# A change to a kernel

A Trainium2 kernel in Tile. Each change is traced through the code before it is run; then its result is given, and at the end why.

## The inputs

From the reference program:

~~~python
kernel_name = 'mk_prb_d2_jaxref_r8_b16a71'
~~~

The reference program's inputs, by name, type and shape:

~~~text
L0_attn_x: float32 [16, 256, 256]
L0_attn_w_qkv: float32 [768, 256]
L0_attn_w_swiglu: float32 [2048, 256]
L0_attn_w_out: float32 [256, 1024]
L0_ffn_gate_w: float32 [256, 32]
L0_ffn_e_bias: float32 [32]
L0_ffn_Wu: float32 [32, 256, 128]
L0_ffn_Wd: float32 [32, 128, 256]
L0_ffn_Wsu: float32 [256, 512]
L0_ffn_Wsd: float32 [512, 256]
L1_attn_Wq_w: float32 [256, 256]
L1_attn_Wq_b: float32 [256]
L1_attn_Wo_w: float32 [256, 256]
L1_attn_Wo_b: float32 [256]
L1_attn_rms_w: float32 [256]
L1_ffn_gate_w: float32 [8, 256]
L1_ffn_gate_b: float32 [8]
L1_ffn_w1: bfloat16 [8, 176, 256]
L1_ffn_w2: bfloat16 [8, 256, 176]
L1_ffn_w3: bfloat16 [8, 176, 256]
L1_ffn_sw1: bfloat16 [176, 256]
L1_ffn_sw2: bfloat16 [256, 176]
L1_ffn_sw3: bfloat16 [176, 256]
~~~

## The kernel

This version passes the check below. Parts that the changes do not touch are left out, as marked.

~~~python
from contextlib import ExitStack
import concourse.bass as bass
import concourse.tile as tile
from concourse import mybir
from concourse._compat import with_exitstack
F32 = mybir.dt.float32
I32 = mybir.dt.int32
BF16 = mybir.dt.bfloat16
F32R = mybir.dt.float32r
U32 = mybir.dt.uint32
AF = mybir.ActivationFunctionType
ALU = mybir.AluOpType
AX = mybir.AxisListType
PSUM = bass.MemoryType.PSUM
P = 128
D = 256
KC = D // P
B, S = 16, 256
T = B * S
GT = 512
NG = T // GT
TT = GT // P
F0 = 1024
NF0 = F0 // P
E0, I0 = 32, 128
NGR, TOPG, TOPK0 = 4, 2, 4
SI = 512
NSI = SI // P
H, DK = 16, 16
HW = 32
HC = H * HW // P
# ... lines 32 to 34 left out
ET = 256
ES = ET // P
MT = (T * TOPK0 + E0 * (ET - 1)) // ET
LN_EPS = 1e-5
RMS_EPS = 1.1920929e-07
NEG = -1e30
RB = T // ET
C_ID, C_TRI, C_ONE, C_MASK = 0, 128, 256, 384
C_COS, C_SIN, C_QS, C_LT, C_IOTA = 512, 544, 576, 578, 594
C_ROW, C_HALF, C_NHALF, C_QM, C_EBASE, C_TOK = 626, 627, 628, 629, 630, 662
C_END = C_TOK + T // P
# ... lines 46 to 72 left out
E = mybir.EngineType
class Weave:
    HOP = 0.2
    def __init__(self, room):
        self.free = {r: [(0.0, i) for i in range(n)] for r, n in room.items()}
        self.clock = {}
        self.events = {}
        self.ready = []
        self.parked = {}
        self.left = 0
    def add(self, gen, key, pace=0.0, begin=0.0):
        self.left += 1
        self.advance([key, pace, begin, None, gen, {}])
    def advance(self, s):
        s[3] = next(s[4], None)
        if s[3] is None:
            self.left -= 1
        else:
            self.park(s)
    def park(self, s):
        for e in s[3][2].get("need", ()):
            if e not in self.events:
                self.parked.setdefault(e, []).append(s)
                return
            s[2] = max(s[2], self.events[e])
        self.ready.append(s)
    def happen(self, e, t):
        self.events[e] = t
        for s in self.parked.pop(e, ()):
            self.park(s)
# ... lines 103 to 105 left out
        get = list(o.get("get", ()))
# ... lines 107 to 122 left out
    def behind(self, s, r, t, first):
        return r in first and s[0] > first[r][0] and t >= first[r][1]
# ... lines 125 to 161 left out
def step(eng, cost, **o):
    return eng, cost, o
# ... lines 164 to 170 left out
):
    nc = tc.nc
    def in_groups(ap):
        return ap.rearrange("(g t p) d -> g p t d", p=P, t=TT)
    def kc_rows(ap):
        return ap.rearrange("(k p) n -> p k n", p=P)
    const = ctx.enter_context(tc.tile_pool(name="const", bufs=1))
    wres = ctx.enter_context(tc.tile_pool(name="wres", bufs=1))
    work = ctx.enter_context(tc.tile_pool(name="work", bufs=2))
    ps = ctx.enter_context(tc.tile_pool(name="ps", bufs=1, space=PSUM))
    dram = ctx.enter_context(tc.tile_pool(name="dram", bufs=1, space=bass.MemoryType.DRAM))
    BIG, MID, BANKS, TWO = 14, 13, 4, 2
    w = Weave(
        dict(
            big=BIG, mid=MID, s=BANKS, f=TWO, up=1, o=1, res=3, pT=2, aT0=1, aT1=1,
            unit=1, xr=3, w=3, mt=2, wc=4, rt=1, pp=2, rt1=1, chunk=4, cb=3, mix1=2,
            at0=1, at1=1,
        )
    )
    def big(shape, name, dtype=F32):
        return work.tile(shape, dtype, tag="big", name=name, bufs=BIG)
    def mid(shape, name, dtype=F32):
        return work.tile(shape, dtype, tag="mid", name=name, bufs=MID)
    quad = ps.tile([P, BANKS, GT], F32, name="quad")
    def bank(shape, i=0):
        n = shape[1] if len(shape) == 2 else shape[1] * shape[2]
        ap = quad[: shape[0], w.ids["s"][i], :n]
        return ap if len(shape) == 2 else ap.rearrange("p (a b) -> p a b", a=shape[1])
    def pair(shape, name):
        return ps.tile(shape, F32, tag="f", name=name, bufs=TWO)
    def either(shape, name):
        if "f" in w.got:
            return pair(shape, name), "f"
        return bank(shape), "s"
    def few(shape, name, dtype=F32, bufs=2):
        return work.tile(shape, dtype, tag=name, name=name, bufs=bufs)
    cst = const.tile([P, C_END], F32, name="cst")
    ident = cst[:, C_ID : C_ID + P]
    tri = cst[:, C_TRI : C_TRI + P]
    ones = cst[:, C_ONE : C_ONE + P]
    nhalf = cst[:, C_NHALF : C_NHALF + 1]
    g0_t = const.tile([P, KC, E0], F32, name="g0")
    eb_t = const.tile([P, E0], F32, name="eb")
    tri_b = const.tile([P, P], BF16, name="tri_b")
    ones_b = const.tile([P, P], BF16, name="ones_b")
    ident_b = const.tile([P, P], BF16, name="ident_b")
    mask_b = const.tile([P, 3 * P], BF16, name="mask_b")
    pairs = const.tile([P, NG * TT * TOPK0, 2], I32, name="pairs")
    slots = const.tile([P, NG * TT * TOPK0], U32, name="slots")
    wq_t = const.tile([P, KC, D + E1], F32, name="wq")
    wo_t = const.tile([P, HC, D], F32, name="wo")
    bq_t = const.tile([P, D], F32, name="bq")
    bo_t = const.tile([P, KC], F32, name="bo")
    rw_t = const.tile([P, KC], F32, name="rw")
    gb_t = const.tile([P, E1], F32, name="gb")
    wqkvsu_t = wres.tile([P, KC, 3 * D + SI], F32, tag="wA", name="wqkvsu")
    wsw_t = wres.tile([P, KC, 2 * F0], F32, tag="wB", name="wsw")
    wdn_t = wres.tile([P, NF0 + NSI, D], F32, tag="wC", name="wdn")
    w3_t = wres.tile([P, KC, NF1 * P], F32R, tag="w3", name="w3")
    late = {}
    vones = [const.tile([P, 2, H, HW], F32, name=f"vones{i}") for i in range(2)]
    turned = [const.tile([P, 2, H, HW], F32, name=f"turned{i}") for i in range(2)]
    rows_d = dram.tile([T, D], F32, name="rows_d")
    res_d = dram.tile([T, D], F32, name="res_d")
    mid_d = dram.tile([T, D], F32, name="mid_d")
    xg, og, rdg, resg, midg = (in_groups(a) for a in (x, out, rows_d, res_d, mid_d))
    y_sorted = dram.tile([MT * ET, D], F32, name="y_sorted")
    ysr = y_sorted.rearrange("(m s p) d -> m p s d", p=P, s=ES)
    perm = dram.tile([E0 * T, 2], I32, name="perm")
    wudr = wud.rearrange("(e p) n -> e p n", p=P)
    def load(name, lat, dst, src, eng=None):
        return name, lat, dst, src, eng
    def loads(items):
        for name, lat, dst, src, eng in items:
            yield step("POOL" if eng else "SP", 0.8 if eng else 0.15, lat=lat, aside=True, gives=[name])
            (eng or nc.sync).dma_start(dst, src)
    def matmul_k(ps_ap, lhs, rhs):
        for k in range(KC):
            nc.tensor.matmul(ps_ap, lhsT=lhs(k), rhs=rhs(k), start=(k == 0), stop=(k == KC - 1))
    def one_hot(fi, n, name):
        m = fi.shape[1]
        oh = mid([P, m, n], name)
        nc.vector.tensor_tensor(
            oh,
            cst[:, C_IOTA : C_IOTA + n].unsqueeze(1).to_broadcast([P, m, n]),
            fi.unsqueeze(2).to_broadcast([P, m, n]),
            ALU.is_equal,
        )
        return oh
    xs, xns, xnTs, rss = {}, {}, {}, {}
    def norms(xt, key, need=lambda t: []):
# ... lines 262 to 294 left out
    at_u = few([P, NG * TT * TOPK0], "at_u", U32, bufs=1)
    count = few([P, E0], "count", BF16, bufs=1)
    scattered = []
    def fetch(g):
        yield step("SP", 0.1, get=["big"], lat=3.0, gives=[("x", g)])
        xs[g] = big([P, TT, D], "x")
        nc.sync.dma_start(xs[g], xg[g])
    def prep(g):
        yield step("DVE", 0.0, get=["pp"], need=[("x", g), "cst"])
        xt = xs[g]
        yield from norms(xt, g)
        xn = xns[g]
        yield step("SP", 0.1, aside=True, lat=2.5, gives=[("rows", g)])
        nc.sync.dma_start(rdg[g], xn)
        for k in range(KC):
            yield step("PE", 0.9, get=["s"] + (["big"] if k == 0 else []))
            if k == 0:
                xnT = xnTs[g] = big([P, KC, GT], "xnT")
            tp = bank([P, TT, P])
            for t in range(TT):
                nc.tensor.transpose(tp[:, t, :], xn[:, t, k * P : (k + 1) * P], ident)
            flat = tp.rearrange("p t n -> p (t n)")
            if k % 2:
                yield step("ACT", 0.6, put=["s"], gives=[("xnT", g)])
                nc.scalar.copy(xnT[:, k, :], flat)
            else:
                yield step("DVE", 0.7, put=["s"])
                nc.vector.tensor_copy(xnT[:, k, :], flat)
        for t in range(TT):
            last = t == TT - 1
            yield step("POOL", 0.8, put=["big", "pp"] if last else [])
            nc.gpsimd.tensor_tensor(xt[:, t, :], xt[:, t, :], xn[:, t, :], ALU.add)
        yield step("SP", 0.1, lat=2.5, put=["big"], gives=[("res", g)])
        nc.sync.dma_start(resg[g], xt)
    def route(g):
        yield step("PE", 3.0, get=["s", "rt"], need=[("xnT", g), "gate0"])
        xnT = xnTs[g]
        lg = bank([P, TT, E0])
        for t in range(TT):
            matmul_k(
# ... lines 335 to 338 left out
        nc.scalar.activation(sc, lg, AF.Exp, scale=-1.0)
# ... lines 340 to 356 left out
        four = [P, TT, NGR, NGR]
# ... lines 358 to 380 left out
        for t in range(TT):
            yield step("DVE", 0.35)
            nc.vector.max(m8[:, t, :], sfc[:, t, :])
            nc.vector.max_index(i8[:, t, :], m8[:, t, :], sfc[:, t, :])
        yield step("DVE", 0.9, get=["mid"])
        nc.vector.tensor_copy(fi.rearrange("p (t k) -> p t k", k=TOPK0), i8[:, :, :TOPK0])
        oh = one_hot(fi, E0, "oh")
        oh4 = oh.rearrange("p (t k) n -> p t k n", k=TOPK0)
        yield step("DVE", 0.8)
        sel = few([P, TT, E0], "r0sel", bufs=1)
        nc.vector.tensor_reduce(sel, oh4.rearrange("p t k n -> p t n k"), AX.X, ALU.add)
        yield step("DVE", 0.5)
        selb = few([P, TT, E0], "selb", BF16)
        nc.vector.tensor_copy(selb, sel)
        yield step("PE", 1.4, get=["s"], need=[("count", g - 1)] if g else [])
        rk = bank([P, TT, E0])
        for t in range(TT):
            before = [count] + [selb[:, i, :] for i in range(t)]
            nc.tensor.matmul(rk[:, t, :], lhsT=tri_b, rhs=selb[:, t, :], start=True, stop=False)
            for i, b in enumerate(before):
                nc.tensor.matmul(rk[:, t, :], lhsT=ones_b, rhs=b, start=False, stop=i == t)
        yield step("DVE", 0.3, put=["s"])
        at = few([P, TT, E0], "at", bufs=1)
        ebase = cst[:, C_EBASE : C_EBASE + E0].unsqueeze(1).to_broadcast([P, TT, E0])
        nc.vector.tensor_tensor(at, rk, ebase, ALU.add)
        yield step("DVE", 0.6, gives=[("count", g)])
        for t in range(TT):
            nc.vector.tensor_tensor(count, count, selb[:, t, :], ALU.add)
        four = [P, TT, TOPK0, E0]
        yield step("DVE", 0.8, get=["mid"])
        oa = mid([P, TT * TOPK0, E0], "oa")
        oa4 = oa.rearrange("p (t k) n -> p t k n", k=TOPK0)
        nc.vector.tensor_tensor(oa4, oh4, at.unsqueeze(2).to_broadcast(four), ALU.mult)
        yield step("DVE", 1.0, put=["mid"])
        pl = few([P, n], "pl")
        nc.vector.tensor_reduce(pl, oa, AX.X, ALU.add)
        nc.vector.tensor_copy(at_u[:, g * n : (g + 1) * n], pl)
        yield step("DVE", 0.8)
        nc.vector.tensor_tensor(oh4, oh4, sc.unsqueeze(2).to_broadcast(four), ALU.mult)
        yield step("DVE", 0.8, put=["mid"])
        wk = few([P, n], "wk")
        nc.vector.tensor_reduce(wk, oh, AX.X, ALU.add)
        yield step("DVE", 0.8, put=["rt"], gives=[("at", g)])
        wk3 = wk.rearrange("p (t k) -> p t k", k=TOPK0)
# ... lines 425 to 435 left out
    def spread(g):
        n = TT * TOPK0
        for i in range(n):
            yield step("POOL", 1.2, need=[("at", g)], gives=[("spread", g)] if i == n - 1 else [])
            c = g * n + i
            ins = nc.gpsimd.indirect_dma_start(
                out=perm,
                out_offset=bass.IndirectOffsetOnAxis(ap=at_u[:, c : c + 1], axis=0),
                in_=pairs[:, c, :],
                in_offset=None,
            ).ins
            if scattered:
                tc.declare_no_dep(ins, group="places", reason="places are distinct")
            tc.add_to_no_dep_group("places", ins)
            scattered.append(ins)
    eid = few([1, P], "eid", I32, bufs=1)
    who = few([P, ES, P], "who", U32, bufs=1)
    share = few([P, ES, P], "share", bufs=1)
    base = few([P, E0], "base", bufs=1)
    def place():
        yield step("PE", 0.3, get=["s"], need=[("count", NG - 1)])
        tot = bank([P, E0])
        nc.tensor.matmul(tot, lhsT=ones_b, rhs=count, start=True, stop=True)
        yield step("DVE", 0.5, put=["s"])
        ni = few([P, E0], "ni", I32, bufs=1)
        nc.vector.tensor_scalar(ni, tot, float(ET - 1), None, ALU.add)
        nc.vector.tensor_scalar(ni, ni, ET.bit_length() - 1, None, ALU.arith_shift_right)
        tiles = few([P, E0], "tiles", bufs=1)
        nc.vector.tensor_copy(tiles, ni)
# ... lines 465 to 477 left out
        nc.vector.tensor_scalar(past, end, row, None, ALU.is_le)
        ecol = few([P, 1], "ecol", bufs=1)
        nc.vector.tensor_reduce(ecol, past, AX.X, ALU.add)
        nc.vector.tensor_scalar(ecol, ecol, float(E0 - 1), None, ALU.min)
        yield step("PE", 0.4, get=["s"], aside=True)
        erow = bank([1, P])
        nc.tensor.matmul(erow, lhsT=ecol, rhs=ident, start=True, stop=True)
        yield step("DVE", 1.1)
        own = few([P, E0], "own", bufs=1)
        nc.vector.tensor_scalar(own, cst[:, C_IOTA : C_IOTA + E0], ecol, None, ALU.is_equal)
        nc.vector.tensor_tensor(own, own, base, ALU.mult)
        blk = few([P, 1], "blk", bufs=1)
        nc.vector.tensor_reduce(blk, own, AX.X, ALU.add)
        nc.vector.tensor_tensor(blk, row, blk, ALU.subtract)
        nc.vector.scalar_tensor_tensor(blk, ecol, float(RB), blk, ALU.mult, ALU.add)
        nc.vector.tensor_scalar(blk, blk, float(E0 * RB - 1), None, ALU.min)
        blk_u = few([P, 1], "blku", U32, bufs=1)
        nc.vector.tensor_copy(blk_u, blk)
        yield step("DVE", 0.2, put=["s"], gives=["eid"])
        nc.vector.tensor_copy(eid, erow)
        yield step("POOL", 1.3, lat=3.0, get=["mid"], need=[("spread", g) for g in range(NG)])
        who_i = mid([P, ET, 2], "who_i", I32)
        ins = nc.gpsimd.indirect_dma_start(
            out=who_i.rearrange("p n o -> p (n o)"),
            out_offset=None,
            in_=perm.rearrange("(b n) o -> b (n o)", n=ET),
            in_offset=bass.IndirectOffsetOnAxis(ap=blk_u, axis=0),
        ).ins
        for s in scattered:
            tc.add_manual_dep(
                ins,
                s.name,
                mybir.DependencyInfo(mybir.DependencyClass.Sync, mybir.DependencyReason.DATA),
                reason="the tokens have landed",
            )
        yield step("DVE", 0.8, get=["mid"], put=["mid"])
        who_f = mid([P, 2, ET], "who_f")
        nc.vector.tensor_copy(who_f[:, 0, :], who_i[:, :, 0])
        nc.vector.tensor_copy(who_f[:, 1, :], who_i.bitcast(F32)[:, :, 1])
        yield step("PE", 0.9, get=["s"], put=["mid"])
        wt = bank([P, 2 * ES, P])
        for i in range(2 * ES):
            nc.tensor.transpose(
                wt[:, i, :], who_f[:, i // ES, i % ES * P : (i % ES + 1) * P], ident
            )
        yield step("DVE", 0.4, gives=["who"])
        nc.vector.tensor_copy(who, wt[:, :ES, :])
        yield step("DVE", 0.4, put=["s"], gives=["share"])
        nc.vector.tensor_copy(share, wt[:, ES:, :])
        yield step("DVE", 0.3)
        nc.vector.tensor_scalar(base, base, float(ET), None, ALU.mult)
# ... lines 529 to 532 left out
        for g in range(NG):
# ... lines 534 to 542 left out
            off = few([P, TT * TOPK0], "off")
            nc.vector.tensor_reduce(off, oh, AX.X, ALU.add)
            nc.vector.tensor_tensor(pl, pl, off, ALU.add)
            nc.vector.tensor_copy(slots[:, g * n : (g + 1) * n], pl)
    wc_ring = work.tile([P, 4, 2 * D], F32, tag="aT", name="wc_ring", bufs=1)
    e1_ring = big([P, 4, D], "e1_ring")
    w.free["big"].pop()
    w_ring = work.tile([P, 3, 2 * I0 + D], F32, tag="pT", name="w_ring", bufs=2)
    xr_ring = work.tile([P, 3, ES * D], F32, tag="pT", name="xr_ring", bufs=2)
    w.free["pT"].clear()
    def fetch_w(m):
        yield step("SP", 1.5, get=["w"], need=["eid"], lat=2.5, gives=[("w", m)])
        v = nc.sync.value_load(eid[0:1, m : m + 1], min_val=0, max_val=E0 - 1)
        nc.sync.dma_start(w_ring[:, m % 3, :], wudr[v])
    def fetch_x(m):
        for i in range(ES):
            yield step(
                "POOL", 1.1, get=["xr"] if i == 0 else [], lat=2.5,
                need=["who"] + [("rows", g) for g in range(NG)],
                gives=[("xr", m)] if i == ES - 1 else [],
            )
            nc.gpsimd.indirect_dma_start(
                out=xr_ring[:, m % 3, i * D : (i + 1) * D],
                out_offset=None,
                in_=rows_d,
                in_offset=bass.IndirectOffsetOnAxis(ap=who[:, i, m : m + 1], axis=0),
            )
    tiles_done = []
    def expert_tile(m):
        yield step("PE", 0.9, get=["s"], need=[("xr", m)], put=["xr"])
        tp = bank([P, KC, ET])
        for k in range(KC):
            for i in range(ES):
                c = i * D + k * P
                nc.tensor.transpose(
                    tp[:, k, i * P : (i + 1) * P], xr_ring[:, m % 3, c : c + P], ident
                )
        yield step("DVE", 0.7, put=["s"], get=["mid"])
        xT = mid([P, KC, ET], "xTr")
        nc.vector.tensor_copy(xT, tp)
        yield step("PE", 0.9, get=["s"], put=["mid"], need=[("w", m)])
        wt = w_ring[:, m % 3, :]
        u = bank([P, ET])
        matmul_k(u, lambda k: wt[:, k * I0 : (k + 1) * I0], lambda k: xT[:, k, :])
        yield step("ACT", 0.4, put=["s"], get=["mid"])
        a = mid([P, ET], "ra")
        nc.scalar.activation(a, u, AF.Relu)
        yield step("ACT", 0.4)
        nc.scalar.activation(a, a, AF.Square)
        yield step("PE", 0.9, get=["s"], put=["mid", "w"])
        o = bank([P, ES, D])
        for i in range(ES):
            nc.tensor.matmul(
                o[:, i, :],
                lhsT=a[:, i * P : (i + 1) * P],
                rhs=wt[:, 2 * I0 :],
                start=True,
                stop=True,
            )
        yield step("ACT", 0.8, get=["mid"], put=["s"], need=["share"])
        y = mid([P, ES, D], "ry")
        for i in range(ES):
            nc.scalar.activation(
                y[:, i, :], o[:, i, :], AF.Identity, scale=share[:, i, m : m + 1]
# ... lines 607 to 609 left out
        yield step(
            "SP", 0.1, put=["mid"] + (["pT", "pT"] if all_done else []), lat=2.5,
            gives=["tiles"] if all_done else [],
        )
        nc.sync.dma_start(ysr[m], y)
    def lane(j, n):
        for m in range(j, MT, n):
            yield from expert_tile(m)
    sums_in, over_e, turns = {}, {}, []
    def mix_tile(g, t):
# ... lines 620 to 623 left out
        lhs = lambda k: xnT[:, k, t * P : (t + 1) * P]
# ... lines 625 to 650 left out
        wc = wc_ring[:, turn, :].rearrange("p (a d) -> p a d", a=2)
        nc.scalar.activation(wc[:, 1, :], qk[:, 1, :], AF.Exp, scale=nk)
        yield step("DVE", 0.5, need=[("v", g, t)], put=["s"], aside=True, gives=[("wc", g, t)])
        nc.vector.scalar_tensor_tensor(wc[:, 0, :], v, r, wc[:, 1, :], ALU.mult, ALU.mult)
        yield step("ACT", 0.45, put=["s"])
        e1 = e1_ring[:, turn, :]
        nc.scalar.activation(e1, qk[:, 0, :], AF.Exp, scale=nq)
        sums_in[g, t] = wc_ring[:, turn, :]
        over_e[g, t] = e1
        yield step("ACT", 0.4, put=["mt"], gives=[("e1", g, t)])
        nc.scalar.activation(e1, e1, AF.Identity, bias=cst[:, C_ONE : C_ONE + 1])
    def mix(g, b):
        ts = (2 * b, 2 * b + 1)
        ys = []
        for j, t in enumerate(ts):
            yield step("PE", 0.86 * (j + 1), get=["s"], need=[("wc", g, i) for i in ts[: j + 1]])
            cum = bank([P, 2, D])
            cumf = cum.rearrange("p a d -> p (a d)")
            for i in range(j + 1):
                nc.tensor.matmul(
                    cumf,
                    lhsT=tri if i == j else ones,
                    rhs=sums_in[g, ts[i]],
                    start=(i == 0),
                    stop=(i == j),
                )
# ... lines 677 to 682 left out
            nc.vector.tensor_tensor(den, cum[:, 0, :], den, ALU.mult)
            ys.append(den)
        yield step("PE", 0.9, get=["s"] + ([] if g in yTs else ["big"]))
        if g not in yTs:
            yTs[g] = big([P, KC, GT], "yT")
        tp = bank([P, KC, S])
        for j in range(2):
            for k in range(KC):
                nc.tensor.transpose(
                    tp[:, k, j * P : (j + 1) * P], ys[j][:, k * P : (k + 1) * P], ident
                )
        last = (g, b) == (NG - 1, 1)
        yield step(
            "ACT", 0.6, gives=[("yT", g, b)],
            put=["s", "wc", "wc"] + (["aT0", "big"] if last else []),
        )
        nc.scalar.copy(yTs[g][:, :, b * S : (b + 1) * S], tp)
    n_down = {}
    def into(g, n, pairs):
        done = n_down.get(g, 0)
        n_down[g] = done + 1
        for k in range(KC):
            for i, (lhs, rhs) in enumerate(pairs):
                nc.tensor.matmul(
                    oTs[g][k],
                    lhsT=lhs(k),
                    rhs=rhs,
                    start=(done == 0 and i == 0),
                    stop=(done == n - 1 and i == len(pairs) - 1),
                )
    def opened(g):
        yield step("PE", 0.0, get=["o"], gives=[("o", g)])
        oTs[g] = [ps.tile([P, GT], F32, tag=f"o{k}", name=f"o{k}", bufs=1) for k in range(KC)]
    def down0(g, c, h):
        into(g, NF0 + NSI, [(lambda k: wdn_t[:, c, k * P : (k + 1) * P], h)])
    def gated(g, f):
        yTe = [("yT", g, b) for b in range(GT // S)]
        yield step("PE", 1.72, get=["unit", "f", "f"], need=yTe + [("o", g), "wsw"])
        yT = yTs[g]
        gg = pair([P, GT], "gg")
        matmul_k(
            gg,
# ... lines 725 to 752 left out
    def turn_back(g, r, bias, after):
        sbs = []
        for k in range(KC):
            last = k == KC - 1
            yield step(
                "ACT" if k or bias is not None else "DVE", 0.65, get=["mid"],
                put=["o"] + after if last else [],
            )
            sb = mid([P, GT], "osb")
            if bias is not None:
                nc.scalar.activation(sb, oTs[g][k], AF.Identity, bias=bias[:, k : k + 1])
            elif k:
                nc.scalar.copy(sb, oTs[g][k])
            else:
                nc.vector.tensor_copy(sb, oTs[g][k])
            sbs.append(sb)
        for j in range(TT // 2):
            last = j == TT // 2 - 1
            yield step("PE", 0.9, get=["f|s"], put=["mid", "mid"] if last else [])
            tp, at = either([P, 2, D], "tpo")
            for t in range(2):
                for k in range(KC):
                    c = (2 * j + t) * P
                    nc.tensor.transpose(
                        tp[:, t, k * P : (k + 1) * P], sbs[k][:, c : c + P], ident
                    )
            yield step("DVE", 0.7, put=[at])
            s = slice(2 * j, 2 * j + 2)
            nc.vector.tensor_tensor(r[:, s, :], r[:, s, :], tp, ALU.add)
    def closed(g):
        yield step("SP", 0.1, get=["big"], need=[("res", g), ("dn", g, 5)], lat=2.5)
        r = big([P, TT, D], "r0")
        nc.sync.dma_start(r, resg[g])
        yield step("PE", 0.0, need=[("dn", g, c) for c in range(NF0 + NSI)])
        yield from turn_back(g, r, None, ["big", "big"] + (["aT1"] if g == NG - 1 else []))
        yield step("SP", 0.1, lat=2.5, put=["big"], gives=[("x1", g)])
        nc.sync.dma_start(midg[g], r)
# ... lines 790 to 792 left out
    def late_w1():
        yield step(
            "POOL", 1.0, lat=8.0, need=[("u", NG - 1, f) for f in range(NF0)], gives=["w1"]
        )
        late["w1"] = wres.tile([P, KC, NF1 * P], F32R, tag="wB", name="w1")
        nc.gpsimd.dma_start(late["w1"], kc_rows(w1))
    def late_w2():
        yield step(
            "POOL", 1.0, lat=8.0, need=[("dn", NG - 1, f) for f in range(NF0 + NSI)], gives=["w2"]
        )
        late["w2"] = wres.tile([P, NF1, D], F32R, tag="wC", name="w2")
        nc.gpsimd.dma_start(late["w2"], kc_rows(w2))
    def scaled():
        for k in range(KC):
            yield step("DVE", 0.3, need=["wq", "rms_w"], gives=["wqs"] if k else [])
            nc.vector.tensor_scalar(
                wq_t[:, k, :D], wq_t[:, k, :D], rw_t[:, k : k + 1], None, ALU.mult
            )
    def heads():
        for i in range(2):
            yield step("POOL", 2.0)
            nc.gpsimd.memset(vones[i][:, :, :, DK:], 1.0)
            yield step("POOL", 2.5)
            nc.gpsimd.memset(turned[i], 0.0)
            yield step("POOL", 0.2, gives=["heads"] if i else [])
            nc.gpsimd.memset(turned[i][:, :, :, 0:1], -1.0)
    def combine(g):
        yield step("SP", 0.1, get=["res", "mix1"], need=[("x1", g)], lat=2.5, gives=[("mix1", g)])
        xt = xs[g] = work.tile([P, TT, D], F32, tag="res", name="res", bufs=3)
        nc.sync.dma_start(xt, midg[g])
        for k in range(TOPK0):
            for t in range(TT):
                last = k == TOPK0 - 1
                yield step(
                    "POOL", 1.1, lat=2.5, need=["tiles", ("slots", g)], aside=True,
                    gives=[("y", g, t)] if last else [],
                )
                c = (g * TT + t) * TOPK0 + k
                nc.gpsimd.indirect_dma_start(
                    out=xt[:, t, :],
                    out_offset=None,
                    in_=y_sorted,
                    in_offset=bass.IndirectOffsetOnAxis(ap=slots[:, c : c + 1], axis=0),
                    compute_op=ALU.add,
                )
        yield from norms(xt, NG + g, lambda t: [("y", g, t)])
        xn = xns[NG + g]
        for k in range(KC):
            yield step("PE", 0.9, get=["f|s"] + (["big"] * 3 if k == 0 else []))
            if k == 0:
                xnT = xnTs[NG + g] = big([P, KC, GT], "xnT1")
                hi, lo = halves[g] = [big([P, KC, GT], n, F32R) for n in ("xnhi", "xnlo")]
            tp, at = either([P, TT, P], "tp1")
            for t in range(TT):
                nc.tensor.transpose(tp[:, t, :], xn[:, t, k * P : (k + 1) * P], ident)
            flat = tp.rearrange("p t n -> p (t n)")
            yield step("ACT", 0.6)
            nc.scalar.copy(hi[:, k, :], flat)
            yield step("ACT", 0.6, aside=True)
            nc.scalar.copy(xnT[:, k, :], flat)
            yield step("DVE", 0.7, put=[at], gives=[("n1", g)] if k else [])
            nc.vector.tensor_tensor(lo[:, k, :], flat, hi[:, k, :].bitcast(F32), ALU.subtract)
        for t in range(TT):
            last = t == TT - 1
            yield step("POOL", 0.8, put=["big"] if last else [], gives=[("xr1", g)] if last else [])
            nc.gpsimd.tensor_tensor(xt[:, t, :], xt[:, t, :], xn[:, t, :], ALU.add)
    def route1(g):
        need = [("lg", g, t) for t in range(TT)]
# ... lines 861 to 865 left out
        yield step("ACT", 0.3)
        nc.scalar.activation(e, e, AF.Exp, scale=-1.0)
        yield step("DVE", 0.5)
        nc.vector.tensor_scalar(u, e, 1.0, None, ALU.add)
# ... lines 870 to 910 left out
        nc.vector.tensor_reduce(
            sel, oh.rearrange("p (t k) n -> p t n k", k=k), AX.X, ALU.add
        )
        cw = few([P, TT, E1 + 1], "cw", bufs=1)
        nc.vector.memset(cw, 0.5)
        nc.vector.scalar_tensor_tensor(cw[:, :, :E1], sel, 0.5, sp, ALU.mult, ALU.mult)
        yield step("PE", 1.0, get=["f|s"])
        tp, at = either([E1 + 1, GT], "tpc")
        for t in range(TT):
            nc.tensor.matmul(
                tp[:, t * P : (t + 1) * P], lhsT=cw[:, t, :], rhs=ident, start=True, stop=True
            )
        yield step("DVE", 0.7, get=["mid"], put=[at])
        cwT = mid([E1 + 1, GT], "cwT")
        nc.vector.tensor_copy(cwT, tp)
        yield step("SP", 0.1, lat=2.5, put=["mid", "rt1"], gives=[("rows1", g)])
        rowses[g] = dram.tile([E1 + 1, GT], F32, tag="cwrows", name="cwrows", bufs=2)
        nc.sync.dma_start(rowses[g], cwT)
    cbs = {}
    def weights_of(g, c):
        yield step("SP", 0.3, get=["cb", "mid"], need=[("rows1", g)], lat=2.8, gives=[("cb", g, c)])
        cb = cbs[g, c] = mid([P, GT], "cb")
        f, end = c * P, (c + 1) * P
        while f < end:
            e = min(f // I1, E1)
            to = end if e == E1 else min(end, (e + 1) * I1)
            nc.sync.dma_start(
                cb[f - c * P : to - c * P, :], rowses[g][e, :].partition_broadcast(to - f)
            )
            f = to
    def rows_of(r):
        return slice(HW * r, HW * (r + 1))
    qks = {}
    def room(g):
        yield step("PE", 0.0, get=[f"aT{g % 2}"], need=[("mix1", g)], gives=[("room", g)])
        aTs[g] = (
            wres.tile([P, HC, GT], F32, tag="wA", name="aT")
            if g % 2
            else work.tile([P, HC, GT], F32, tag="aT", name="aT", bufs=1)
        )
        logits[g] = few([P, TT, E1], "lgs")
    def project(g, b):
# ... lines 953 to 997 left out
        nc.vector.tensor_tensor(r3, r3, tmp, ALU.add)
        for two in range(HC // 2):
            yield step("PE", 0.9, get=["f|s"] + (["big", "big"] if two == 0 else []))
            if two == 0:
                kT, qT = qks[g, b] = [big([P, HC, S], n) for n in ("kT", "qT")]
            tp, at = flip(tu, two)
            cs = slice(2 * two, 2 * two + 2)
            yield step("ACT", 0.6, aside=True, gives=[("kT", g, b, two)])
            nc.scalar.copy(kT[:, cs, :], tp)
            yield step("ACT", 0.6, put=[at], gives=[("qT", g, b, two)])
            nc.scalar.activation(qT[:, cs, :], tp, AF.Identity, scale=cst[:, C_QS : C_QS + 1])
    def flip(src, two):
        flat = src.rearrange("p j h w -> p j (h w)")
        tp, at = either([P, 2, S], "tpq")
        for i in range(2):
            c = (2 * two + i) * P
            for j in range(2):
                nc.tensor.transpose(tp[:, i, j * P : (j + 1) * P], flat[:, j, c : c + P], ident)
        return tp, at
    def maxima(g, b, c):
        need = [("kT", g, b, c // 2), ("qT", g, b, c // 2)]
        yield step("PE", 1.65, get=["s"] * 4, need=need)
        kT, qT = qks[g, b]
        for r in range(4):
            nc.tensor.matmul(
                quad[:, r, : 3 * P], lhsT=ident_b, rhs=mask_b, start=True, stop=False
            )
        for i in range(2):
            n = (i + 1) * P
            for r in range(4):
                nc.tensor.matmul(
                    quad[:, r, i * P : i * P + n],
                    lhsT=qT[rows_of(r), c, i * P : (i + 1) * P],
                    rhs=kT[rows_of(r), c, :n],
                    start=False,
                    stop=(i == 1),
                )
        for i in range(2):
            n = (i + 1) * P
            yield step(
                "DVE", 0.6 * (i + 1), put=["s"] * 4 if i else [],
                gives=[("max", g, b, c)] if i else [],
            )
            nc.vector.tensor_reduce(
                turned[b][:, i, c * 4 : c * 4 + 4, 0], quad[:, :, i * P : i * P + n], AX.X, ALU.max
            )
    def shifts(g, b):
        for two in range(HC // 2):
            yield step(
                "PE", 0.9, get=["f|s"], need=[("max", g, b, 2 * two + i) for i in range(2)]
            )
            tp, at = flip(turned[b], two)
            yield step("ACT", 0.6, put=[at], gives=[("mT", g, b, two)])
            nc.scalar.activation(
                qks[g, b][1][:, 2 * two : 2 * two + 2, :], tp, AF.Identity,
                scale=cst[:, C_QM : C_QM + 1],
            )
        yield step("POOL", 0.2)
        nc.gpsimd.memset(turned[b][:, :, :, 0:1], -1.0)
    def weigh(g, b, c):
        yield step("PE", 1.0, get=["s"] * 4, need=[("mT", g, b, c // 2)])
        kT, mT = qks[g, b]
        for i in range(2):
            q, n = (0, 2 * P) if i == 0 else (2 * P, P)
            for r in range(4):
                nc.tensor.matmul(
                    quad[:, r, q : q + n],
                    lhsT=kT[rows_of(r), c, i * P : (i + 1) * P],
                    rhs=mT[rows_of(r), c, i * P :],
                    start=True,
                    stop=True,
                )
        yield step("ACT", 1.5, get=["pT"], put=["s"] * 4)
        pT = work.tile([P, 3, 4, P], F32, tag="pT", name="pT", bufs=2)
        nc.scalar.activation(
            pT.rearrange("p b r n -> p r b n"),
            quad[:, :, : 3 * P].rearrange("p r (b n) -> p r b n", n=P),
            AF.Exp,
        )
        yield step("POOL", 1.1)
        own = pT.rearrange("p b r n -> p b (r n)")[:, 0:3:2, :]
        nc.gpsimd.affine_select(
            own,
            own,
            pattern=[[0, 2], [0, 4], [1, P]],
            base=0,
            channel_multiplier=-1,
            compare_op=ALU.is_ge,
            fill=0.0,
        )
        yield step("PE", 0.95, get=["f|s"], put=["pT"])
        o, at = either([P, S], "po")
        for i in range(2):
            for r in range(4):
                nc.tensor.matmul(
                    o[rows_of(r), i * P :],
                    lhsT=vones[b][:, i, c * 4 + r, :],
                    rhs=pT[:, 2 * i : i + 2, r, :],
                    start=(i == 0),
                    stop=(i == 1),
                )
        yield step("ACT", 0.4, put=[at], gives=[("po", g, b, c)])
        nc.scalar.copy(aTs[g][:, c, b * S : (b + 1) * S], o)
    def shares(g, b):
# ... lines 1102 to 1106 left out
        sums = dram.tile([4, HC, S], F32, tag="sums", name="sums", bufs=2)
# ... lines 1108 to 1118 left out
        over_d = dram.tile([4, HC, S], F32, tag="over", name="over", bufs=2)
# ... lines 1120 to 1127 left out
    WO = 4
    RUSH = 10.0
    def attended(g):
        for i in range(WO):
            yield step(
                "PE", 1.75, need=[("o", NG + g), ("aT", g, 0), ("aT", g, 1), "wo"],
                put=[f"aT{g % 2}"] if i == WO - 1 else [], gives=[("dn1", g, NF1 + i)],
            )
            into(
                NG + g,
                NF1 + WO,
                [(lambda k: wo_t[:, i, k * P : (k + 1) * P], aTs[g][:, i, :])],
            )
    def chunk(g, c):
        hs = []
        yield step("PE", 0.95, get=["chunk", "up", "f"], need=[("n1", g), "w1", "w3", ("o", NG + g)])
        for name in ("w1", "w3"):
            if name == "w3":
                yield step("PE", 0.95, aside=True, get=["f"], put=["up"], gives=[("h3", g, c)])
            w_t = late["w1"] if name == "w1" else w3_t
            h = pair([P, GT], name)
            n = 2 * KC
            for i in range(n):
                nc.tensor.matmul(
                    h,
                    lhsT=w_t[:, i // 2, c * P : (c + 1) * P],
                    rhs=halves[g][i % 2][:, i // 2, :],
                    start=(i == 0),
                    stop=(i == n - 1),
                )
            hs.append(h)
        yield step("ACT", 0.6, get=["mid"], rush=RUSH)
        s = mid([P, GT], "sh")
        nc.scalar.activation(s, hs[0], AF.Tanh, scale=0.5)
        yield step("DVE", 0.7, put=["f"], rush=RUSH)
        nc.vector.scalar_tensor_tensor(s, s, 1.0, hs[0], ALU.add, ALU.mult)
        yield step("DVE", 0.7, put=["f"], need=[("h3", g, c)], rush=RUSH)
        nc.vector.tensor_tensor(s, s, hs[1], ALU.mult)
        yield step("POOL", 1.3, need=[("cb", g, c)], put=["cb", "mid"])
        nc.gpsimd.tensor_tensor(s, s, cbs.pop((g, c)), ALU.mult)
        yield step("ACT", 0.62, get=["mid"])
        hi = mid([P, GT], "hhi", F32R)
        nc.scalar.copy(hi, s)
        yield step("DVE", 0.75, get=["mid"], put=["mid"])
        lo = mid([P, GT], "hlo", F32R)
        nc.vector.tensor_tensor(lo, s, hi.bitcast(F32), ALU.subtract)
        yield step("PE", 0.95, need=["w2"], put=["mid", "mid", "chunk"], gives=[("dn1", g, c)])
        lhs = lambda k: late["w2"][:, c, k * P : (k + 1) * P]
        into(NG + g, NF1 + WO, [(lhs, hi), (lhs, lo)])
    def closed1(g):
        need = [("dn1", g, c) for c in range(NF1 + WO)] + [("xr1", g)]
        yield step("PE", 0.0, need=need, put=["big", "big"])
        yield from turn_back(NG + g, xs[g], bo_t, [])
        yield step("SP", 0.1, lat=2.5, put=["res"])
        nc.sync.dma_start(og[g], xs[g])
# ... lines 1183 to 1295 left out
def kernel(**inputs):
# ... lines 1297 to 1301 left out
    def padded(w):
        return np.concatenate([w, np.zeros((NF1 * P - F1, D), w.dtype)], 0)
# ... lines 1304 to 1308 left out
    def up(w, sw):
        return padded(np.concatenate([a[w].reshape(E1 * I1, D), a[sw]], 0)).T
# ... lines 1311 to 1341 left out
    for name, v in arrays.items():
        v = np.ascontiguousarray(v)
        sent[f"in_{name}"] = v
        args.append(
            nc.dram_tensor(f"in_{name}", v.shape, mybir.dt.from_np(v.dtype), kind="ExternalInput").ap()
        )
    args.append(nc.dram_tensor("out", (T, D), F32, kind="ExternalOutput").ap())
# ... lines 1349 to 1353 left out
~~~

## The check

Each version is built for the chip and then run in the instruction-level simulator with its race detector on. The run must end, and the outputs must be finite and agree with the reference within bounds. A version can fail by a data race, a semaphore race, a deadlock, NaN or inf, wrong values, a read of memory that it has not written, or a refusal by the build. The simulator fills memory that was never written with NaN and refuses most reads of bytes that still belong to an earlier tile. Tile gives a tile its slot at its first write; tiles of one tag take their slots in the order in which the code first writes them, while other ready work may be reordered; a deadlock over slots is found when the kernel is built. The race detector takes semaphore waits and drains, with what follows from them, as order. Queue order serves between TensorE's matmuls and transposes, except in the row-tile case below; on another engine it does not order a compute instruction's write after an earlier compute instruction's read, whatever the distance. It also counts as data races, when nothing orders them, two engines on one PSUM bank and 32-partition quadrant, reads included; two matmuls from different row tiles of one tiling mode into one bank and quadrant; and two Pool instructions in which different Q7 cores both read or both write the same 16 partitions, the cores being counted from each operand's start partition. A wait on an engine's compute instruction covers its earlier compute instructions. Most reads of SBUF or PSUM bytes last written under another tensor's name are refused, padding included.

## Change 1, to the kernel above

~~~diff
--- before.py
+++ after.py
@@ -191,10 +191,10 @@
         return work.tile(shape, dtype, tag="big", name=name, bufs=BIG)
     def mid(shape, name, dtype=F32):
         return work.tile(shape, dtype, tag="mid", name=name, bufs=MID)
-    quad = ps.tile([P, BANKS, GT], F32, name="quad")
+    banks = [ps.tile([P, GT], F32, name=f"bank{i}") for i in range(BANKS)]
     def bank(shape, i=0):
         n = shape[1] if len(shape) == 2 else shape[1] * shape[2]
-        ap = quad[: shape[0], w.ids["s"][i], :n]
+        ap = banks[w.ids["s"][i]][: shape[0], :n]
         return ap if len(shape) == 2 else ap.rearrange("p (a b) -> p a b", a=shape[1])
     def pair(shape, name):
         return ps.tile(shape, F32, tag="f", name=name, bufs=TWO)
@@ -229,6 +229,7 @@
     w3_t = wres.tile([P, KC, NF1 * P], F32R, tag="w3", name="w3")
     late = {}
     vones = [const.tile([P, 2, H, HW], F32, name=f"vones{i}") for i in range(2)]
+    tops = [const.tile([P, H, 3], F32, name=f"tops{i}") for i in range(2)]
     turned = [const.tile([P, 2, H, HW], F32, name=f"turned{i}") for i in range(2)]
     rows_d = dram.tile([T, D], F32, name="rows_d")
     res_d = dram.tile([T, D], F32, name="res_d")
@@ -390,7 +391,7 @@
         sel = few([P, TT, E0], "r0sel", bufs=1)
         nc.vector.tensor_reduce(sel, oh4.rearrange("p t k n -> p t n k"), AX.X, ALU.add)
         yield step("DVE", 0.5)
-        selb = few([P, TT, E0], "selb", BF16)
+        selb = few([P, TT, E0], "selb", BF16, bufs=1)
         nc.vector.tensor_copy(selb, sel)
         yield step("PE", 1.4, get=["s"], need=[("count", g - 1)] if g else [])
         rk = bank([P, TT, E0])
@@ -1018,34 +1019,36 @@
         need = [("kT", g, b, c // 2), ("qT", g, b, c // 2)]
         yield step("PE", 1.65, get=["s"] * 4, need=need)
         kT, qT = qks[g, b]
+        four = [bank([P, 3 * P], r) for r in range(4)]
         for r in range(4):
-            nc.tensor.matmul(
-                quad[:, r, : 3 * P], lhsT=ident_b, rhs=mask_b, start=True, stop=False
-            )
+            nc.tensor.matmul(four[r], lhsT=ident_b, rhs=mask_b, start=True, stop=False)
         for i in range(2):
             n = (i + 1) * P
             for r in range(4):
                 nc.tensor.matmul(
-                    quad[:, r, i * P : i * P + n],
+                    four[r][:, i * P : i * P + n],
                     lhsT=qT[rows_of(r), c, i * P : (i + 1) * P],
                     rhs=kT[rows_of(r), c, :n],
                     start=False,
                     stop=(i == 1),
                 )
-        for i in range(2):
-            n = (i + 1) * P
-            yield step(
-                "DVE", 0.6 * (i + 1), put=["s"] * 4 if i else [],
-                gives=[("max", g, b, c)] if i else [],
-            )
+        for r in range(4):
+            yield step("DVE", 0.55, put=["s"], gives=[("max", g, b, c)] if r == 3 else [])
             nc.vector.tensor_reduce(
-                turned[b][:, i, c * 4 : c * 4 + 4, 0], quad[:, :, i * P : i * P + n], AX.X, ALU.max
+                tops[b][:, c * 4 + r, :],
+                four[r].rearrange("p (i n) -> p i n", n=P),
+                AX.X,
+                ALU.max,
             )
     def shifts(g, b):
         for two in range(HC // 2):
-            yield step(
-                "PE", 0.9, get=["f|s"], need=[("max", g, b, 2 * two + i) for i in range(2)]
-            )
+            yield step("DVE", 0.4, need=[("max", g, b, 2 * two + i) for i in range(2)])
+            hs = slice(8 * two, 8 * two + 8)
+            nc.vector.tensor_copy(turned[b][:, 0, hs, 0], tops[b][:, hs, 0])
+            nc.vector.tensor_tensor(
+                turned[b][:, 1, hs, 0], tops[b][:, hs, 1], tops[b][:, hs, 2], ALU.max
+            )
+            yield step("PE", 0.9, get=["f|s"])
             tp, at = flip(turned[b], two)
             yield step("ACT", 0.6, put=[at], gives=[("mT", g, b, two)])
             nc.scalar.activation(
@@ -1057,23 +1060,24 @@
     def weigh(g, b, c):
         yield step("PE", 1.0, get=["s"] * 4, need=[("mT", g, b, c // 2)])
         kT, mT = qks[g, b]
+        four = [bank([P, 3 * P], r) for r in range(4)]
         for i in range(2):
             q, n = (0, 2 * P) if i == 0 else (2 * P, P)
             for r in range(4):
                 nc.tensor.matmul(
-                    quad[:, r, q : q + n],
+                    four[r][:, q : q + n],
                     lhsT=kT[rows_of(r), c, i * P : (i + 1) * P],
                     rhs=mT[rows_of(r), c, i * P :],
                     start=True,
                     stop=True,
                 )
-        yield step("ACT", 1.5, get=["pT"], put=["s"] * 4)
-        pT = work.tile([P, 3, 4, P], F32, tag="pT", name="pT", bufs=2)
-        nc.scalar.activation(
-            pT.rearrange("p b r n -> p r b n"),
-            quad[:, :, : 3 * P].rearrange("p r (b n) -> p r b n", n=P),
-            AF.Exp,
-        )
+        for r in range(4):
+            yield step("ACT", 0.495, get=[] if r else ["pT"], put=["s"])
+            if r == 0:
+                pT = work.tile([P, 3, 4, P], F32, tag="pT", name="pT", bufs=2)
+            nc.scalar.activation(
+                pT[:, :, r, :], four[r].rearrange("p (b n) -> p b n", n=P), AF.Exp
+            )
         yield step("POOL", 1.1)
         own = pT.rearrange("p b r n -> p b (r n)")[:, 0:3:2, :]
         nc.gpsimd.affine_select(
~~~

### Trace

1. The hunks in order.
 - `quad`, one PSUM tile of four banks, becomes `banks`, four tiles of [128, 512] F32. `bank()` indexes that list with `w.ids["s"][i]`.
 - New `tops[0..1]`, [128, 16, 3] F32, are placed in `const`.
 - `selb` goes from 2 buffers to 1.
 - `maxima` takes `four` from `bank(..., r)`, with one reduction per bank into `tops`, each with `put=["s"]`.
 - `shifts` gains a DVE step that moves `tops` into `turned[b][:, :, hs, 0]`, and its PE step loses the need on "max".
 - `weigh` uses `four` too, with four Exp activations into `pT[:, :, r, :]`, each putting one "s".

2. PSUM space. Each `bank{i}` is 512 * 4 = 2048 bytes, exactly one bank. Four of these, two of tag "f", and `o0` and `o1` give 4 + 2 + 2 = 8 banks, the whole PSUM. Could the four tiles share one slot, the pool having `bufs=1`? The list `vones = [const.tile(..., name=f"vones{i}") ...]` has the same form in a `bufs=1` pool, and both of its tiles stay in use, so distinct names get distinct slots.

3. SBUF space. `tops` adds 2 * 16 * 3 * 4 = 384 bytes per partition. `selb` is 4 * 32 * 2 = 256 bytes, and one copy goes. Net growth is 128 bytes. The whole total cannot be formed from the printed lines, and the growth is small.

4. `selb` with one slot. Can route(1) want it while route(0) still holds it? `route` begins with `get=["s", "rt"]`, `rt=1`, and puts "rt" only in the step that gives ("at", g). The readers of `selb`, the `rk` matmuls and the `count` additions, are both traced before that put. The write of `selb` for g=1 therefore comes after every reader for g=0, and no reader of g=0 depends on g=1. No cycle over the slot arises.

5. Indices of `four`. `maxima` does `get=["s"] * 4`, and `BANKS` is 4, so four ids are taken and they are distinct. `bank([P, 3 * P], r)` has n = 384, inside 512. The list is built right after the get, before another step can alter `w.ids`. How ids are recorded in `w.ids` is in left-out lines. The printed signature already has `i=0` and the subscript `[i]`, which fits a list holding one id per get.

6. Accumulation in `maxima`. For r=0: the mask matmul has start=True over columns 0..383. Then i=0 adds into 0..127 and i=1 adds into 128..383, both with start=False. Clearing covers one bank on the quadrants written, and each r has its own bank, so r=3 does not disturb r=0. The bits of all 384 columns are set by the mask. This matches the old layout, bank for bank.

7. Row tiles. Before, row tile r always wrote bank r. Now the ids may be permuted, so a bank written from row tile 2 earlier may later be written from row tile 0. Does anything order the two? The earlier matmul is followed by a DVE or ACT read of that bank, which waits on it, and the new matmul must wait for that read. In `weigh` the read covers all 384 columns, and in `maxima` `four[r]` is read whole. Matmul, read, matmul is a chain of semaphore waits, so the different row tiles are ordered. Within one trip, bank `four[r]` takes only row tile r besides the 128-row mask.

8. The single puts. Step r reads `four[r]` and puts one "s". Suppose another stream takes a bank between r=0 and r=3: is it the bank just read? If the scheduler returns ids in the order taken, step 0 returns the id of `four[0]`, and the next writer only has a tracked write-after-read. If it returned the last one, `four[3]` would be overwritten in trace order before its read, giving wrong values. The lines that take and return ids (107 to 122, 125 to 161) are left out, so this rests unseen. The printed code does not settle it.

9. Reduction and layout. `four[r].rearrange("p (i n) -> p i n", n=128)` is [128, 3, 128], reduced on X to [128, 3], and `tops[b][:, c * 4 + r, :]` is [128, 3]. Entry 0 is the maximum for queries 0..127 over keys 0..127. Entries 1 and 2 are queries 128..255 over key halves 0 and 1, because i=1 writes 128..383. The old second reduction covered exactly 128..383, so `max(tops 1, tops 2)` equals it.

10. `shifts`. For two=0, `hs` = 0..7, the heads of c=0 (0..3) and c=1 (4..7). For two=1, it is 8..15, of c=2 and c=3. The need names ("max", g, b, 2*two + i) for i=0, 1, given at r == 3, so every `tops` entry in `hs` is written before it is read. The copy and the max write [128, 8] slices with SBUF inputs all starting at partition 0, legal on VectorE and never in different quadrants. Both query halves of column 0 are filled before `flip(turned[b], two)`, traced next in the same generator. `flip` with two=0 reads chunks 0 and 1, which are heads 0..7.

11. Reuse of `tops` and `turned`. Could `maxima` for the next group overwrite `tops[b]` first? It needs ("kT", g+1, b, ...), given only after `project` uses its source tile. The old code wrote `turned[b]` directly from the same point, under an equal constraint, and the write has now moved later. It is still before the closing `memset(..., -1.0)` in the same generator. The calls joining these generators are left out. Tile orders DVE, PE and POOL accesses to `turned` and `tops` by semaphores.

12. `weigh`. `pT` is allocated at r=0, where "pT" is got, and the four activations write `pT[:, :, r, :]`, [128, 3, 128], from `four[r]` viewed as [128, 3, 128]. Together they fill 3 * 4 * 128 elements, all before `affine_select` and the `po` matmuls. The old rearranged output gave element (b, r, n) the same place. ScalarE may read PSUM. The PE writes i=0 to 0..255 and i=1 to 256..383, with start=True on both; the second clears bits but no data, and nothing accumulates afterwards.

13. Bank conflicts. After `four[0]` is freed, PE may write it while DVE or ACT reads `four[1]`. These are different banks, which the Trainium skill's PSUM page says run clean together. In the same bank, tile tracking orders the engines. Deadlock among "s" holders: each reduction or Exp needs nothing further of "s", so early puts only release sooner.

14. Weighing. No printed line gives a fault. The riskiest new access is the read of `four[3]` after three banks have gone back. It closes if ids return in taking order, for which the one-at-a-time form and the `i` argument speak, though the deciding lines are unseen. For the rest of the data path, `gives=[("max", g, b, c)] if r == 3` closes the reads of `tops`. Wrong values from a mismatched id is the runner-up. The forecast is a pass.

Verdict before the run: it passes the check (chance of passing: 83 in 100).

### Result

The version passed the check.

## Why change 1 passed

A near version read memory that it had not written, or went out of bounds:

~~~text
RuntimeError: Attempt to read data for psum tensor quad (id: 5) accessed memory that's potentially conflicting with
  - bank0 (line 195, id: 1)
  - bank1 (line 195, id: 2)
  - bank2 (line 195, id: 3)
  - bank3 (line 195, id: 4)
~~~

From that version to this one (the hunks that bear on the fault; 19 others are left out):

~~~diff
--- before.py
+++ after.py
@@ -192,33 +192,5 @@
     def mid(shape, name, dtype=F32):
         return work.tile(shape, dtype, tag="mid", name=name, bufs=MID)
-    top = nc.psum_base, nc.psum_top
-    banks = [nc.alloc_psum_tensor(f"bank{i}", [P, GT], F32).ap() for i in range(BANKS)]
-    below = nc.psum_base, nc.psum_top
-    nc.psum_base, nc.psum_top = top
-    quad = nc.alloc_psum_tensor("quad", [P, BANKS, GT], F32).ap()
-    assert (nc.psum_base, nc.psum_top) == below
-    number = {b.tensor.name: i for i, b in enumerate(banks)}
-    written, reading = {}, {}
-    def after(ins, of):
-        tc.add_manual_dep(
-            ins.ins,
-            of.ins.name,
-            mybir.DependencyInfo(mybir.DependencyClass.Sync, mybir.DependencyReason.DATA),
-            reason="the same banks",
-        )
-    def noted(ins, out):
-        i = number.get(out.tensor.name)
-        if i is not None:
-            written[i] = ins
-            if i in reading:
-                after(ins, reading.pop(i))
-    def matmul(out, **o):
-        noted(nc.tensor.matmul(out, **o), out)
-    def transpose(out, src):
-        noted(nc.tensor.transpose(out, src, ident), out)
-    def read_across(ins):
-        for i in range(BANKS):
-            after(ins, written[i])
-            reading[i] = ins
+    banks = [ps.tile([P, GT], F32, name=f"bank{i}") for i in range(BANKS)]
     def bank(shape, i=0):
         n = shape[1] if len(shape) == 2 else shape[1] * shape[2]
@@ -1043,13 +1020,12 @@
         yield step("PE", 1.65, get=["s"] * 4, need=need)
         kT, qT = qks[g, b]
+        four = [bank([P, 3 * P], r) for r in range(4)]
         for r in range(4):
-            matmul(
-                banks[r][:, : 3 * P], lhsT=ident_b, rhs=mask_b, start=True, stop=False
-            )
+            nc.tensor.matmul(four[r], lhsT=ident_b, rhs=mask_b, start=True, stop=False)
         for i in range(2):
             n = (i + 1) * P
             for r in range(4):
-                matmul(
-                    banks[r][:, i * P : i * P + n],
+                nc.tensor.matmul(
+                    four[r][:, i * P : i * P + n],
                     lhsT=qT[rows_of(r), c, i * P : (i + 1) * P],
                     rhs=kT[rows_of(r), c, :n],
@@ -1057,23 +1033,21 @@
                     stop=(i == 1),
                 )
-        for i in range(2):
-            n = (i + 1) * P
-            yield step(
-                "DVE", 0.6 * (i + 1), put=["s"] * 4 if i else [],
-                gives=[("max", g, b, c)] if i else [],
-            )
-            read_across(
-                nc.vector.tensor_reduce(
-                    turned[b][:, i, c * 4 : c * 4 + 4, 0],
-                    quad[:, :, i * P : i * P + n],
-                    AX.X,
-                    ALU.max,
-                )
+        for r in range(4):
+            yield step("DVE", 0.55, put=["s"], gives=[("max", g, b, c)] if r == 3 else [])
+            nc.vector.tensor_reduce(
+                tops[b][:, c * 4 + r, :],
+                four[r].rearrange("p (i n) -> p i n", n=P),
+                AX.X,
+                ALU.max,
             )
     def shifts(g, b):
         for two in range(HC // 2):
-            yield step(
-                "PE", 0.9, get=["f|s"], need=[("max", g, b, 2 * two + i) for i in range(2)]
-            )
+            yield step("DVE", 0.4, need=[("max", g, b, 2 * two + i) for i in range(2)])
+            hs = slice(8 * two, 8 * two + 8)
+            nc.vector.tensor_copy(turned[b][:, 0, hs, 0], tops[b][:, hs, 0])
+            nc.vector.tensor_tensor(
+                turned[b][:, 1, hs, 0], tops[b][:, hs, 1], tops[b][:, hs, 2], ALU.max
+            )
+            yield step("PE", 0.9, get=["f|s"])
             tp, at = flip(turned[b], two)
             yield step("ACT", 0.6, put=[at], gives=[("mT", g, b, two)])
@@ -1087,9 +1061,10 @@
         yield step("PE", 1.0, get=["s"] * 4, need=[("mT", g, b, c // 2)])
         kT, mT = qks[g, b]
+        four = [bank([P, 3 * P], r) for r in range(4)]
         for i in range(2):
             q, n = (0, 2 * P) if i == 0 else (2 * P, P)
             for r in range(4):
-                matmul(
-                    banks[r][:, q : q + n],
+                nc.tensor.matmul(
+                    four[r][:, q : q + n],
                     lhsT=kT[rows_of(r), c, i * P : (i + 1) * P],
                     rhs=mT[rows_of(r), c, i * P :],
@@ -1097,13 +1072,11 @@
                     stop=True,
                 )
-        yield step("ACT", 1.5, get=["pT"], put=["s"] * 4)
-        pT = work.tile([P, 3, 4, P], F32, tag="pT", name="pT", bufs=2)
-        read_across(
+        for r in range(4):
+            yield step("ACT", 0.495, get=[] if r else ["pT"], put=["s"])
+            if r == 0:
+                pT = work.tile([P, 3, 4, P], F32, tag="pT", name="pT", bufs=2)
             nc.scalar.activation(
-                pT.rearrange("p b r n -> p r b n"),
-                quad[:, :, : 3 * P].rearrange("p r (b n) -> p r b n", n=P),
-                AF.Exp,
-            )
-        )
+                pT[:, :, r, :], four[r].rearrange("p (b n) -> p b n", n=P), AF.Exp
+            )
         yield step("POOL", 1.1)
         own = pT.rearrange("p b r n -> p b (r n)")[:, 0:3:2, :]
~~~

The easiest place to break is the read of the four banks in `maxima` and `weigh`. The parent wrote and read one tile, `quad`. Here each matmul writes `four[r]`, a slice of a tile `bank{i}`. Each `tensor_reduce` and each Exp `activation` reads that same `four[r]`, so the name that wrote the bytes is the name that reads them.

The near version wrote through `banks[r]` but read all four at once through a second tensor laid over the same PSUM: `quad[:, :, i * P : i * P + n]` in `maxima` and `quad[:, :, : 3 * P]` in `weigh`. Its `read_across` added semaphore order, but the check goes by owner. The message refuses a read for `psum tensor quad` that conflicts with `bank0` to `bank3`. It does not say which of the two reads was met; likely the one in `maxima`, since `weigh` needs the maxima. The deciding rule comes from the check's statement and the message: most reads of bytes last written under another tensor's name are refused, and the reads of `quad` here are among them.

Splitting the read per bank removes the need for `quad`. The cost is `tops`, whose entries 1 and 2 are joined by the `ALU.max` in `shifts`. They cover columns 128..383, as the old second reduction did. `put=["s"]` after each read releases a bank singly.

On a chip. No chip run of this version is shown, and a pass in the simulator leaves that open.

The trace in hindsight. The forecast was right. Steps 5 to 7, 9, 10 and 12 carry it: four distinct ids, 384 columns per bank written and read through `four[r]`, and heads 0..7 for `two=0`. The recounts agree: 8 PSUM banks, 384 bytes for `tops`, net growth 128.

No step stated the rule on tensor names, though steps 7, 9 and 12 trace writer and reader to one tile. Step 8 rested on left-out lines about the order in which ids come back, and step 14 ranked that as the risk. The pass shows no wrong values from it in the simulator, but the lines stay unseen. Steps 3, 5 and 11 also leaned on left-out lines, for the SBUF total, for `w.ids` and for the calls that join the generators.

To carry over. When one PSUM tile is split into tiles per bank, check that every read that used to span the banks now goes through the tile whose name wrote the bytes. Added semaphore order does not satisfy the simulator's ownership check on an overlaid tensor.
